# A change to a kernel

A Trainium2 kernel in raw Bass. Each change is traced through the code before it is run; then its result is given, and at the end why.

## The inputs

From the reference program:

~~~python
kernel_name = 'mk_conv_seq_d1_conv_nhwc128_r2_e515cf'
_drawn_inputs = setup_inputs
def setup_inputs(seed: int=0):
    np.random.seed(seed)
    _w = jnp.asarray
    def _rec_inputs():
        import jax
        import jax.numpy as jnp
        _gk = jax.random.key(seed)
        x = -0.0002928 + 1 * jax.random.normal(jax.random.fold_in(_gk, 1), (8, 32, 32, 64), jnp.float32)
        return x
    x = _rec_inputs()
    def _L0_conv_setup():
        import jax, jax.numpy as jnp
        import numpy as np
        GROUPS = 8
        EPS = 1e-05
        def group_norm(x, gamma, beta):
            B, H, W, C = x.shape
            g = GROUPS
            xg = x.reshape(B, H, W, g, C // g)
            mean = jnp.mean(xg, axis=(1, 2, 4), keepdims=True)
            var = jnp.var(xg, axis=(1, 2, 4), keepdims=True)
            xg = (xg - mean) / jnp.sqrt(var + EPS)
            return gamma * xg.reshape(B, H, W, C) + beta
        key = jax.random.key(seed)
        ks = jax.random.split(key, 6)
        B, H, W, C = (8, 32, 32, 64)
        s = 1.0 / np.sqrt(C)
        return {'x': jax.random.normal(ks[0], (B, H, W, C), jnp.float32), 'gamma': jnp.ones((C,), jnp.float32), 'beta': jnp.zeros((C,), jnp.float32), 'wq': jax.random.normal(ks[1], (C, C), jnp.float32) * s, 'bq': jnp.zeros((C,), jnp.float32), 'wk': jax.random.normal(ks[2], (C, C), jnp.float32) * s, 'bk': jnp.zeros((C,), jnp.float32), 'wv': jax.random.normal(ks[3], (C, C), jnp.float32) * s, 'bv': jnp.zeros((C,), jnp.float32), 'wp': jax.random.normal(ks[4], (C, C), jnp.float32) * s, 'bp': jnp.zeros((C,), jnp.float32)}
    _L0_conv_all = _L0_conv_setup()
    _L0_conv_in = {k: v for k, v in _L0_conv_all.items() if k in ('gamma', 'beta', 'wq', 'bq', 'wk', 'bk', 'wv', 'bv', 'wp', 'bp')}
    del _L0_conv_all
    return {'x': x, 'L0_conv_gamma': _L0_conv_in['gamma'], 'L0_conv_beta': _L0_conv_in['beta'], 'L0_conv_wq': _L0_conv_in['wq'], 'L0_conv_bq': _L0_conv_in['bq'], 'L0_conv_wk': _L0_conv_in['wk'], 'L0_conv_bk': _L0_conv_in['bk'], 'L0_conv_wv': _L0_conv_in['wv'], 'L0_conv_bv': _L0_conv_in['bv'], 'L0_conv_wp': _L0_conv_in['wp'], 'L0_conv_bp': _L0_conv_in['bp']}
def setup_inputs(seed=0):
    import zlib
    import numpy as np
    out = dict(_drawn_inputs(seed))
    spreads = {'L0_conv_gamma': (1.0, 0.2),
     'L0_conv_beta': (0.0, 0.1),
     'L0_conv_bq': (0.0, 0.562),
     'L0_conv_bk': (0.0, 0.8),
     'L0_conv_bv': (0.0, 0.1),
     'L0_conv_bp': (0.0, 0.1)}
    factors = {}
    for name, (base, spread) in spreads.items():
        noise = np.random.default_rng([zlib.crc32(name.encode()), seed]).standard_normal(out[name].shape)
        drawn = base * np.exp(spread * noise) if base else spread * noise
        out[name] = jnp.asarray(drawn.astype(out[name].dtype))
    for name, factor in factors.items():
        out[name] = (out[name] * factor).astype(out[name].dtype)
    return out
~~~

## The kernel

This version passes the check below. Parts that the changes do not touch are left out, as marked.

~~~python
import numpy as np
import concourse.bass as bass
from concourse import mybir
from contextlib import ExitStack
def attention_block(nc, x, bp, beta, packed_in, x_turned, out):
    fp32 = mybir.dt.float32
    fp32r = mybir.dt.float32r
    ALU = mybir.AluOpType
    ACT = mybir.ActivationFunctionType
    AX = mybir.AxisListType
    BATCH, HEIGHT, WIDTH, C = x.shape
    PIXELS = HEIGHT * WIDTH
    P = 128
    T = PIXELS // P
    HALF = PIXELS // 2
    PAIRS = T // 2
    DEN_TILES = 4
    ROWS = P // DEN_TILES
    SCALE = float(C) ** -0.5
    EPS = 1e-5
    RING = 3
    SUMS = T - 1
    DMA = 16
    COLUMNS = 5
    CONSTS = 2 * P + COLUMNS
    x_nat = x.rearrange("b h w c -> b (h w) c").rearrange("b (p t) c -> b p (t c)", p=P)
    out_nat = out.rearrange("b h w c -> b (h w) c").rearrange("b (p t) c -> b p (t c)", p=P)
    def in_all_partitions(v):
        return v.rearrange("(o c) -> o c", o=1).to_broadcast([P, C])
    ctx = ExitStack()
    with ctx:
        def sb(name, shape, dt=fp32):
            return ctx.enter_context(nc.sbuf_tensor(name, shape, dt))
        def ps(name, shape):
            return ctx.enter_context(nc.psum_tensor(name, shape, fp32))
        def sem(name):
            return ctx.enter_context(nc.semaphore(name))
# ... lines 38 to 61 left out
        residual = [sb(f"residual{z}", [P, T * C]) for z in range(BATCH)]
# ... lines 63 to 69 left out
        inv_den = sb("inv_den", [P, BATCH, T])
# ... lines 71 to 88 left out
        y_out = [sb(f"y_out{u}", [P, T * C]) for u in range(2)]
        scores = [ps(f"scores{u}", [P, PIXELS]) for u in range(2)]
# ... lines 91 to 98 left out
        max_placed = [sem(f"max_placed{u}") for u in range(2)]
        y_stored = [sem(f"y_stored{u}") for u in range(2)]
# ... lines 101 to 103 left out
        guard_done = sem("guard_done")
# ... lines 105 to 139 left out
        q_first_lo_done = sem("q_first_lo_done")
        q_lo_done = sem("q_lo_done")
        k_first_hi_done = sem("k_first_hi_done")
        k_hi_done = sem("k_hi_done")
        keys_done = sem("keys_done")
        first_step_done = sem("first_step_done")
        step_done = sem("step_done")
        first_lo_done = sem("first_lo_done")
        step_hi_done = sem("step_hi_done")
        step_lo_done = sem("step_lo_done")
        chunk_made = sem("chunk_made")
        max_done = sem("max_done")
        maxT_made = sem("maxT_made")
        maxT_copied = sem("maxT_copied")
        scores_made = sem("scores_made")
        exp_done = sem("exp_done")
        pv_done = sem("pv_done")
        attn_copied = sem("attn_copied")
        sum_done = sem("sum_done")
        last_sum_done = sem("last_sum_done")
        den_made = sem("den_made")
        den_copied = sem("den_copied")
        den_turned = sem("den_turned")
        inv_done = sem("inv_done")
        w_vp_s_done = sem("w_vp_s_done")
        y_made = sem("y_made")
        y_mul_done = sem("y_mul_done")
        y_done = sem("y_done")
        def pixels(ap):
            return ap.rearrange("p (t c) -> p t c", t=T)
        def per_channel(ap):
            return ap.unsqueeze(1).to_broadcast([P, T, C])
        def exists(b):
            return b < BATCH
        def flip_of(b, i):
            return (i + 1) % 2 if b == 0 else i % 2
        MEAN_ROW = slice(2 * P, 2 * P + C)
        GAIN_ROW = slice(2 * P + C, 3 * P)
        FIRST_GAIN_ROW = slice(3 * P, 3 * P + C)
        BIAS_ROW = slice(3 * P + C, 4 * P)
        LAST = BATCH - 1
        block = ctx.enter_context(nc.Block())
        @block.sync
        def _(sp):
            def load_turned(z):
                sp.dma_start(x_T[z][:, :], x_turned[z]).then_inc(xT_loaded[z], DMA)
            def load_x(z):
                sp.dma_start(values[z][:, :], x_nat[z]).then_inc(x_loaded[z], DMA)
            def place_max(p):
                sp.wait_ge(maxT_copied, p)
                if p <= 2:
                    sp.wait_ge(rows_cleared, 2)
                else:
                    sp.wait_ge(scores_made, T * (p - 1))
                for row in (0, C):
                    sp.dma_start(max_rows[p % 2][row:row + 1, :].bitcast(fp32).rearrange("o (t q) -> o t q", t=T),
                                 max_T[p % 2][:, :].bitcast(fp32)).then_inc(max_placed[p % 2], DMA)
            def store(b):
                sp.wait_ge(y_done, b + 1)
                sp.dma_start(out_nat[b], y_out[b % 2][:, :]).then_inc(y_stored[b % 2], DMA)
            load_turned(0)
            sp.dma_start(packed[:, 0:CONSTS], packed_in[:, 0:CONSTS]).then_inc(consts_loaded, DMA)
            load_turned(1)
            sp.dma_start(packed[:, CONSTS:], packed_in[:, CONSTS:]).then_inc(weights_loaded, DMA)
            for of, to in ((bp, bp_all), (beta, beta_all)):
                sp.dma_start(to[:, :], in_all_partitions(of)).then_inc(rows_loaded, DMA)
            load_x(0)
            load_turned(2)
            load_x(1)
            for z in range(3, BATCH):
                load_turned(z)
                load_x(z - 1)
            load_x(LAST)
            for b in range(LAST):
                place_max(b + 1)
                if b > 0:
                    store(b - 1)
            store(LAST - 1)
            for h in range(2):
                half = slice(h * HALF // 2, (h + 1) * HALF // 2)
                sp.wait_ge(y_done, LAST + PAIRS * (h + 1))
                sp.dma_start(out_nat[LAST][:, half], y_out[LAST % 2][:, half]).then_inc(last_stored, DMA)
            sp.wait_ge(y_stored[0], DMA * (BATCH // 2))
            sp.wait_ge(y_stored[1], DMA * (BATCH // 2 - 1))
            sp.wait_ge(last_stored, 2 * DMA)
        @block.gpsimd
        def _(pool):
            def rstd_of(z):
                pool.wait_ge(var_eps_done, z + 1)
                nc.gpsimd.tensor_tensor(rstd[:, z:z + 1], var_eps[:, z:z + 1], minus_half[:, :],
                                        ALU.pow).then_inc(rstd_done, 1)
            def first_steps(s):
                pool.wait_ge(keys_done, s + 1)
                nc.gpsimd.tensor_tensor(step[s][:, :], keys[s][:, P:HALF], keys[s][:, 0:HALF - P],
                                        ALU.subtract).then_inc(first_step_done, 1)
            def split_first(s):
                if s == 0:
                    pool.wait_ge(k_first_hi_done, 1)
                    pool.wait_ge(keys_done, 1)
                else:
                    pool.wait_ge(k_hi_done, s)
                if s >= RING:
                    pool.wait_ge(scores_made, T * (s - RING + 1))
                nc.gpsimd.tensor_tensor(first_lo[s % RING][:, :], keys[s % 2][:, 0:P],
                                        k_hi[s % RING][:, 0:P].bitcast(fp32), ALU.subtract).then_inc(first_lo_done, 1)
            def split_step(s):
                pool.wait_ge(step_hi_done, s + 1)
                nc.gpsimd.tensor_tensor(step_lo[s % RING][:, :], step[s % 2][:, :],
                                        step_hi[s % RING][:, :].bitcast(fp32), ALU.subtract).then_inc(step_lo_done, 1)
            def sum_probs(b, i):
                if i == 1:
                    pool.wait_ge(exp_done, T * b + 2)
                    if b >= 2:
                        pool.wait_ge(den_made, b - 1)
                    so_far = probs[0]
                else:
                    pool.wait_ge(exp_done, T * b + i + 1)
                    pool.wait_ge(sum_done, SUMS * b + i - 1)
                    so_far = prob_sum[b % 2]
                nc.gpsimd.tensor_tensor(prob_sum[b % 2][:, :], so_far[:, :], probs[i][:, :],
                                        ALU.add).then_inc(sum_done, 1)
            nc.gpsimd.memset(minus_half[:, :], -0.5).then_inc(half_done, 1)
            pool.wait_ge(half_done, 1)
            nc.gpsimd.memset(max_rows[0][:, :].bitcast(fp32), 0.0).then_inc(rows_cleared, 1)
            nc.gpsimd.memset(max_rows[1][:, :].bitcast(fp32), 0.0).then_inc(rows_cleared, 1)
            rstd_of(0)
            pool.wait_ge(rows_loaded, 2 * DMA)
            nc.gpsimd.tensor_tensor(beta_bp[:, :], beta_all[:, :], bp_all[:, :], ALU.add).then_inc(beta_bp_done, 1)
            rstd_of(1)
            first_steps(0)
# ... lines 270 to 291 left out
        def _(act):
            def sum_turned(z):
                act.wait_ge(xT_loaded[z], DMA)
                if z > 1:
                    act.wait_ge(sum_T_done, z - 1)
                nc.scalar.activation(unused[0][:, :], x_T[z][:, :], ACT.Copy,
                                     accum_out=sum_T[:, z:z + 1]).then_inc(sum_T_done, 1)
            def copy_mean(z):
                act.wait_ge(mean_made, z + 1)
                if z == 3:
                    act.wait_ge(var_eps_done, z)
                if z > 3:
                    act.wait_ge(den_made, z - 3)
                nc.scalar.copy(minus_mean[:, z:z + 1], misc[:, 2 * P:2 * P + 1]).then_inc(mean_done, 1)
            def sum_squares(z):
                if z < 2:
                    act.wait_ge(first_mean_done, z + 1)
                else:
                    act.wait_ge(mean_done, z - 1)
                if z > 0:
                    act.wait_ge(squares_done, z)
                nc.scalar.activation(unused[1][:, :], x_T[z][:, :], ACT.Square, bias=minus_mean[:, z:z + 1],
                                     accum_out=square_sum[:, z:z + 1]).then_inc(squares_done, 1)
            def gain_of(s):
                act.wait_ge(rstd_done, s + 1)
                nc.scalar.activation(gain_col[:, s:s + 1], rstd[:, s:s + 1], ACT.Identity,
                                     scale=gamma_col).then_inc(gain_done, 1)
            def round_q(s, x_half, made_in):
                half = slice(x_half * HALF, (x_half + 1) * HALF)
                if x_half == 0:
                    act.wait_ge(q_made, s + 1)
                nc.scalar.activation(q_hi[s % RING][:, half], made_in, ACT.Identity,
                                     bias=bias_q[:, 0:1]).then_inc(q_hi_done, 1)
            def copy_keys(s, made_in):
                act.wait_ge(k_made, s + 1)
                if s == 0:
                    act.wait_ge(k_first_hi_done, 1)
                if s >= 2:
                    act.wait_ge(first_lo_done, s - 1)
                nc.scalar.activation(keys[s % 2][:, :], made_in, ACT.Identity,
                                     bias=bias_k[:, 0:1]).then_inc(keys_done, 1)
            def round_k(s):
                act.wait_ge(keys_done, s + 1)
                nc.scalar.copy(k_hi[s % RING][:, :], keys[s % 2][:, :]).then_inc(k_hi_done, 1)
            def round_step(s):
                if s < 2:
                    act.wait_ge(first_step_done, s + 1)
                else:
                    act.wait_ge(step_done, s - 1)
                nc.scalar.copy(step_hi[s % RING][:, :], step[s % 2][:, :]).then_inc(step_hi_done, 1)
            def exp_tile(b, i):
                act.wait_ge(scores_made, T * b + i + 1)
                if b > 0:
                    act.wait_ge(pv_done, T * (b - 1) + i + 1)
                    act.wait_ge(sum_done, SUMS * (b - 1) + max(i, 1))
                nc.scalar.activation(probs[i][:, :], scores[flip_of(b, i)][:, :], ACT.Exp,
                                     scale=SCALE).then_inc(exp_done, 1)
            def copy_attn(b):
                act.wait_ge(pv_done, T * b + T)
                if b >= 2:
                    act.wait_ge(y_made, b - 1)
                nc.scalar.copy(attn_T[b % 2][:, :], attn[:, :]).then_inc(attn_copied, 1)
            def copy_den(b, made_in):
                act.wait_ge(den_made, b + 1)
                if b >= 2:
                    act.wait_ge(den_turned, b - 1)
                nc.scalar.copy(den_rows[b % 2][:, :], made_in[:, 0:PIXELS // DEN_TILES]).then_inc(den_copied, 1)
            def scale_w_vp(b):
                if b >= 2:
                    act.wait_ge(y_made, b - 1)
                if b == 0:
                    act.wait_ge(first_gain_done, 1)
                else:
                    act.wait_ge(gain_done, b)
                nc.scalar.activation(w_vp_s[b % 2][:, :], w_vp[:, :], ACT.Identity,
                                     scale=gain_col[:, b:b + 1]).then_inc(w_vp_s_done, 1)
            act.wait_ge(ones_done, 1)
            nc.scalar.activation(table_use[:, :], ones[:, 0:1], ACT.Exp)
            act.wait_ge(consts_loaded, DMA)
            nc.scalar.activation(minus_identity[:, :], identity, ACT.Identity, scale=-1.0).then_inc(minus_identity_done, 1)
            sum_squares(0)
            sum_turned(1)
# ... lines 374 to 397 left out
            nc.scalar.activation(xn[1][:, :], centred_T[:, :], ACT.Identity,
                                 scale=gain_col[:, 1:2]).then_inc(second_xn_done, 1)
            round_step(0)
            sum_turned(2)
# ... lines 402 to 407 left out
            for b in range(BATCH):
# ... lines 409 to 421 left out
                if exists(z):
                    copy_mean(z)
                if b == LAST:
                    scale_w_vp(b - 1)
                if b > 0:
                    copy_den(b - 1, misc)
                exp_tile(b, 4)
                if b == 0:
                    gain_of(s)
                if exists(z):
                    sum_squares(z)
                exp_tile(b, 5)
                if 0 < b < LAST:
                    scale_w_vp(b - 1)
                exp_tile(b, 6)
                exp_tile(b, 7)
                if exists(s):
                    round_q(s, 0, scores[1][:, 0:HALF])
                    copy_keys(s, scores[0][:, 0:HALF])
                    round_q(s, 1, scores[1][:, HALF:PIXELS])
                    round_k(s)
                    round_step(s)
            scale_w_vp(LAST)
            copy_den(LAST, wide)
            act.wait_ge(pv_done, T * BATCH)
            for h in range(2):
                half = slice(h * HALF // 2, (h + 1) * HALF // 2)
                nc.scalar.copy(attn_T[LAST % 2][:, half], attn[:, half]).then_inc(attn_copied, 1)
        @block.vector
        def _(dve):
            def add_eps(z, minus_variance):
                dve.wait_ge(var_made, z + 1)
                if z >= 3:
                    dve.wait_ge(maxT_made, z - 2)
                nc.vector.tensor_scalar(var_eps[:, z:z + 1], minus_variance, -1.0, EPS, ALU.mult,
                                        ALU.add).then_inc(var_eps_done, 1)
            def normalise(s):
                dve.wait_ge(gain_done, s)
                dve.wait_ge(mean_done, s - 1)
                dve.wait_ge(q_made, s - 1)
                dve.wait_ge(k_made, s - 1)
                nc.vector.tensor_scalar(xn[s % 2][:, :], x_T[s][:, :], minus_mean[:, s:s + 1], gain_col[:, s:s + 1],
                                        ALU.add, ALU.mult).then_inc(xn_done, 1)
            def centre(s):
                dve.wait_ge(x_loaded[s], DMA)
                if s == 0:
                    dve.wait_ge(first_mean_row_made, 1)
                else:
                    dve.wait_ge(rows_made, s)
                    if s >= 2:
                        dve.wait_ge(den_turned, s - 1)
                nc.vector.tensor_tensor(pixels(values[s][:, :]), pixels(values[s][:, :]), per_channel(misc[:, MEAN_ROW]),
                                        ALU.add).then_inc(centred_done, 1)
            def scale(s):
                dve.wait_ge(rows_made, max(s, 1))
                dve.wait_ge(centred_done, s + 1)
                gain_row = misc[:, FIRST_GAIN_ROW if s == 0 else GAIN_ROW]
                nc.vector.tensor_tensor(pixels(residual[s][:, :]), pixels(values[s][:, :]), per_channel(gain_row),
                                        ALU.mult).then_inc(scaled_done, 1)
            def add_bias(s):
                dve.wait_ge(scaled_done, s + 1)
                nc.vector.tensor_tensor(pixels(residual[s][:, :]), pixels(residual[s][:, :]),
                                        per_channel(misc[:, BIAS_ROW]), ALU.add).then_inc(residual_done, 1)
            def split_q(s, x_half, made_in):
                half = slice(x_half * HALF, (x_half + 1) * HALF)
                dve.wait_ge(q_hi_done, 2 * s + x_half + 1)
                nc.vector.scalar_tensor_tensor(q_lo[s % RING][:, half], made_in, bias_q[:, 0:1],
                                               q_hi[s % RING][:, half].bitcast(fp32), ALU.add,
                                               ALU.subtract).then_inc(q_lo_done, 1)
            def key_steps(s):
                dve.wait_ge(keys_done, s + 1)
                dve.wait_ge(step_lo_done, s - 1)
                nc.vector.scalar_tensor_tensor(step[s % 2][:, :], scores[0][:, P:HALF], bias_k[:, 0:1],
                                               keys[s % 2][:, 0:HALF - P], ALU.add,
                                               ALU.subtract).then_inc(step_done, 1)
            def reduce_chunk(p, j, made_in):
                if not exists(p):
                    return
                dve.wait_ge(chunk_made, T * p + j + 1)
                nc.vector.reduce_max(chunk_max[:, p, j:j + 1], made_in[:, :], AX.X).then_inc(max_done, 1)
            def copy_maxT(p):
                dve.wait_ge(maxT_made, p)
                if p >= 3:
                    dve.wait_ge(max_placed[p % 2], 2 * DMA * ((p - 1) // 2))
                nc.vector.tensor_copy(max_T[p % 2][:, :], misc[0:T, 0:P]).then_inc(maxT_copied, 1)
            def invert(b, made_in):
                dve.wait_ge(den_turned, b + 1)
                turned = made_in[:, 0:2 * P:ROWS].rearrange("p (k a c) -> p k a c", k=2, a=2)
                nc.vector.reciprocal(inv_den[:, b, :].rearrange("p (c k a) -> p k a c", c=2, k=2),
                                     turned).then_inc(inv_done, 1)
            def divide(b):
                dve.wait_ge(y_made, b + 1)
                dve.wait_ge(inv_done, b + 1)
                nc.vector.tensor_tensor(pixels(misc[:, :]), pixels(misc[:, :]),
                                        inv_den[:, b, :].unsqueeze(2).to_broadcast([P, T, C]),
                                        ALU.mult).then_inc(y_mul_done, 1)
            def finish(b):
                dve.wait_ge(y_mul_done, b + 1)
                dve.wait_ge(residual_done, b + 1)
                if b >= 2:
                    dve.wait_ge(y_stored[b % 2], DMA * (b // 2))
                nc.vector.tensor_tensor(y_out[b % 2][:, :], misc[:, :], residual[b][:, :],
                                        ALU.add).then_inc(y_done, 1)
            def sum_last(b, i):
                if i == 1:
                    dve.wait_ge(exp_done, T * b + 2)
                    dve.wait_ge(den_made, b - 1)
                    so_far = probs[0]
                else:
                    dve.wait_ge(exp_done, T * b + i + 1)
                    dve.wait_ge(last_sum_done, i - 1)
                    so_far = prob_sum[b % 2]
                nc.vector.tensor_tensor(prob_sum[b % 2][:, :], so_far[:, :], probs[i][:, :],
                                        ALU.add).then_inc(last_sum_done, 1)
            nc.vector.memset(ones[:, :], 1.0).then_inc(ones_done, 1)
            nc.vector.memset(minus_ones[:, :], -1.0).then_inc(minus_done, 1)
            nc.vector.memset(w_vp[:, :], 0.0).then_inc(zeros_done, 1)
            dve.wait_ge(minus_done, 1)
            nc.vector.tensor_copy(guard[:, :], minus_ones[:, :]).then_inc(guard_done, 1)
            dve.wait_ge(xT_loaded[0], DMA)
            nc.vector.reduce_sum(sum_T[:, 0:1], x_T[0][:, :], AX.X).then_inc(first_sum_done, 1)
            dve.wait_ge(mean_made, 1)
            nc.vector.tensor_copy(minus_mean[:, 0:1], attn[:, 0:1]).then_inc(first_mean_done, 1)
            add_eps(0, attn[:, 1:2])
            dve.wait_ge(consts_loaded, DMA)
            dve.wait_ge(rstd_done, 1)
            nc.vector.tensor_tensor(gain_col[:, 0:1], rstd[:, 0:1], gamma_col, ALU.mult).then_inc(first_gain_done, 1)
            dve.wait_ge(first_mean_done, 1)
            dve.wait_ge(first_gain_done, 1)
            nc.vector.tensor_scalar(xn[0][:, :], x_T[0][:, :], minus_mean[:, 0:1], gain_col[:, 0:1],
                                    ALU.add, ALU.mult).then_inc(first_xn_done, 1)
            dve.wait_ge(mean_made, 2)
            dve.wait_ge(biases_made, 1)
            nc.vector.tensor_copy(minus_mean[:, 1:2], wide[:, HALF + 2:HALF + 3]).then_inc(first_mean_done, 1)
            nc.vector.tensor_tensor(bias_q[:, :], wide[:, HALF:HALF + 1], bq_col, ALU.add).then_inc(bias_qk_done, 1)
            nc.vector.tensor_tensor(bias_k[:, :], wide[:, HALF + 1:HALF + 2], bk_col, ALU.add).then_inc(bias_qk_done, 1)
            dve.wait_ge(beta_bp_done, 1)
            dve.wait_ge(bias_out_made, 1)
            nc.vector.tensor_tensor(bias_out[:, :], wide[:, P:P + C], beta_bp[:, :], ALU.add).then_inc(bias_out_done, 1)
            dve.wait_ge(bias_qk_done, 2)
            dve.wait_ge(k_made, 1)
            nc.vector.tensor_scalar(k_hi[0][:, :], attn[:, :], bias_k[:, 0:1], None, ALU.add).then_inc(k_first_hi_done, 1)
            centre(0)
            add_eps(1, wide[:, HALF + 3:HALF + 4])
# ... lines 566 to 570 left out
            for b in range(LAST):
# ... lines 572 to 591 left out
                if b == 0:
                    scale(0)
                reduce_chunk(p, 5, wide)
                if b == 0:
                    add_bias(0)
                scale(p)
                reduce_chunk(p, 6, wide)
                add_bias(p)
                reduce_chunk(p, 7, wide)
                if exists(z):
                    add_eps(z, misc[:, 2 * P:2 * P + 1])
                copy_maxT(p)
                if exists(s):
                    split_q(s, 0, scores[1][:, 0:HALF])
                    key_steps(s)
                    split_q(s, 1, scores[1][:, HALF:PIXELS])
            b = LAST
            divide(b - 2)
            finish(b - 2)
            for i in range(1, 5):
                sum_last(b, i)
            invert(b - 1, misc)
            for i in range(5, T):
                sum_last(b, i)
            divide(b - 1)
            finish(b - 1)
            invert(b, wide[:, HALF:PIXELS])
            dve.wait_ge(inv_done, BATCH)
            dve.wait_ge(residual_done, BATCH)
            dve.wait_ge(y_stored[b % 2], DMA * (b // 2))
            for t in range(T):
                h, k = divmod(t, PAIRS)
                dve.wait_ge(y_made, b + 1 + h)
                nc.vector.scalar_tensor_tensor(y_out[b % 2][:, t * C:(t + 1) * C],
                                               scores[0][:, h * HALF + k * C:h * HALF + (k + 1) * C], inv_den[:, b, t:t + 1],
                                               residual[b][:, t * C:(t + 1) * C], ALU.mult, ALU.add).then_inc(y_done, 1)
        @block.tensor
        def _(pe):
            def column_halves():
                return slice(0, C), slice(C, P)
            def group_mean(z, to):
                for cols in column_halves():
                    product = nc.tensor.matmul(to[cols, :], minus_mean_of_group[:, cols], sum_T[:, z:z + 1], start=True,
                                               stop=True)
                product.then_inc(mean_made, 1)
            def group_variance(z, to):
                for cols in column_halves():
                    product = nc.tensor.matmul(to[cols, :], minus_mean_of_group[:, cols], square_sum[:, z:z + 1],
                                               start=True, stop=True)
                product.then_inc(var_made, 1)
            def in_row(col, to):
                return nc.tensor.matmul(to, col.to_broadcast([C, P]), identity[0:C, 0:C], start=True, stop=True)
            def rows_of(p):
                if p == 1:
                    in_row(gain_col[0:C, 0:1], misc[:, FIRST_GAIN_ROW])
                in_row(minus_mean[0:C, p:p + 1], misc[:, MEAN_ROW])
                in_row(gain_col[0:C, p:p + 1], misc[:, GAIN_ROW])
                nc.tensor.matmul(misc[:, BIAS_ROW], identity[0:C, 0:1].to_broadcast([C, P]), bias_out[0:C, :], start=True,
                                 stop=True).then_inc(rows_made, 1)
            def project_k(s, to):
                for cols in column_halves():
                    product = nc.tensor.matmul(to[cols, :], wk2[:, cols], xn[s % 2][:, :], start=True, stop=True)
                product.then_inc(k_made, 1)
            def project_q(s, to):
                for x_half in range(2):
                    rows = slice(x_half * C, (x_half + 1) * C)
                    product = nc.tensor.matmul(to[x_half], wq2[rows, :], xn[s % 2][rows, :], start=True, stop=True)
                product.then_inc(q_made, 1)
            def max_chunk(p, j, to):
                chunk = slice(j * P, (j + 1) * P)
                for r in range(2):
                    rows, half = slice(r * C, (r + 1) * C), slice(r * HALF, (r + 1) * HALF)
                    product = nc.tensor.matmul(to[:, half], q_hi[p % RING][rows, chunk], k_hi[p % RING][rows, :],
                                               start=True, stop=True)
                product.then_inc(chunk_made, 1)
            def next_max_chunk(p, j):
                if not exists(p):
                    return
                if j == 0:
                    pe.wait_ge(q_hi_done, 2 * p + 2)
                    pe.wait_ge(k_hi_done, p)
                pe.wait_ge(max_done, T * p + j)
                max_chunk(p, j, wide)
            def transpose_max(p):
                pe.wait_ge(max_done, T * p + T)
                nc.tensor.matmul(misc[0:T, 0:P], chunk_max[:, p, :], identity, start=True,
                                 stop=True).then_inc(maxT_made, 1)
            def score_terms(b, i, terms, final):
                tt, flip = i // 2, flip_of(b, i)
                u = b % RING
                for x_half, r, term in [(x, x ^ flip, term) for term in terms for x in range(2)]:
                    rows, half = slice(r * C, (r + 1) * C), slice(x_half * HALF, (x_half + 1) * HALF)
                    queries = (q_hi[u], q_hi[u], q_lo[u], max_rows[b % 2])[term]
                    if tt == 0:
                        weights = (k_hi[u][rows, 0:P], first_lo[u][rows, :], k_hi[u][rows, 0:P], guard[rows, :])[term]
                    else:
                        tile = slice((tt - 1) * P, tt * P)
                        weights = (step_hi[u][rows, tile], step_lo[u][rows, tile], step_hi[u][rows, tile])[term]
                    product = nc.tensor.matmul(scores[flip][:, half], weights, queries[rows, half],
                                               start=(tt == 0 and term == 0), stop=(final and term == terms[-1]),
                                               skip_group_check=True)
                if final:
                    product.then_inc(scores_made, 1)
            def subtract_first_max(i, chunks):
                for j in chunks:
                    pe.wait_ge(max_done, j + 1)
                    product = nc.tensor.matmul(scores[flip_of(0, i)][:, j * P:(j + 1) * P],
                                               chunk_max[:, 0, j:j + 1].to_broadcast([P, P]), minus_identity[:, :],
                                               start=False, stop=(j == T - 1), skip_group_check=True)
                    if j == T - 1:
                        product.then_inc(scores_made, 1)
            def buffer_free(b, i):
                p = b + 1
                if i >= 2:
                    pe.wait_ge(exp_done, T * b + i - 1)
                elif b == 1:
                    pe.wait_ge(exp_done, T)
                else:
                    pe.wait_ge(exp_done, T * b + i - 1)
                if i == 0 and exists(p):
                    pe.wait_ge(keys_done, p + 1)
                    pe.wait_ge(step_done, p - 1)
                if i == 1 and exists(p):
                    pe.wait_ge(q_lo_done, 2 * p)
            def first_tiles(b):
                pe.wait_ge(first_lo_done, b + 1)
                pe.wait_ge(q_lo_done, 2 * b)
                if b == 1:
                    pe.wait_ge(guard_done, 1)
                buffer_free(b, 0)
                score_terms(b, 0, (0, 1, 2), False)
                pe.wait_ge(max_placed[b % 2], 2 * DMA * ((b + 1) // 2))
                score_terms(b, 0, (3,), True)
                buffer_free(b, 1)
                score_terms(b, 1, (0, 1, 2, 3), True)
            def next_tile(b, i):
                if i == 2:
                    pe.wait_ge(step_lo_done, b + 1)
                buffer_free(b, i)
                score_terms(b, i, (0, 1, 2), True)
            def weigh_values(b, i):
                tt, flip = i // 2, flip_of(b, i)
                pe.wait_ge(exp_done, T * b + i + 1)
                if i == 0:
                    pe.wait_ge(centred_done, b + 1)
                    if b > 0:
                        pe.wait_ge(attn_copied, b)
                    else:
                        pe.wait_ge(q_lo_done, 1)
                for x_half in range(2):
                    t = 2 * tt + (x_half ^ flip)
                    product = nc.tensor.matmul(attn[x_half * C:(x_half + 1) * C, :], values[b][:, t * C:(t + 1) * C],
                                               probs[i][:, x_half * HALF:(x_half + 1) * HALF], start=(i == 0),
                                               stop=(i == T - 1), skip_group_check=True)
                product.then_inc(pv_done, 1)
            def denominators(b, term, to):
                n = PIXELS // DEN_TILES
                for g in range(DEN_TILES):
                    product = nc.tensor.matmul(to[g * ROWS:(g + 1) * ROWS, 0:n], ones[:, 0:ROWS],
                                               term[:, g * n:(g + 1) * n], start=True, stop=True)
                product.then_inc(den_made, 1)
            def turn_denominators(b, to):
                pe.wait_ge(den_copied, b + 1)
                for k in range(2):
                    turned = nc.tensor.transpose(to[:, k * P:(k + 1) * P], den_rows[b % 2][:, k * P:(k + 1) * P], identity)
                turned.then_inc(den_turned, 1)
            def project_outcome(b):
                pe.wait_ge(attn_copied, b + 1)
                pe.wait_ge(w_vp_s_done, b + 1)
                for tt in range(PAIRS):
                    for cols in column_halves():
                        queries = slice(tt * P + cols.start, tt * P + cols.stop)
                        product = nc.tensor.matmul(misc[cols, tt * P:(tt + 1) * P], attn_T[b % 2][:, queries],
                                                   w_vp_s[b % 2][:, :], start=True, stop=True)
                product.then_inc(y_made, 1)
            def keep_warm(to, products):
                for _ in range(products):
                    nc.tensor.matmul(to[:, 0:P], ones[:, :], ones[:, :], start=True, stop=True)
            pe.wait_ge(ones_done, 1)
            keep_warm(scores[1], 6)
            pe.wait_ge(consts_loaded, DMA)
            pe.wait_ge(first_sum_done, 1)
            group_mean(0, attn[:, 0:1])
# ... lines 775 to 779 left out
            group_variance(0, attn[:, 1:2])
            pe.wait_ge(weights_loaded, DMA)
            for rows in column_halves():
                nc.tensor.matmul(wide[rows, 0:C], w_v_turned, w_p, start=True, stop=True)
            nc.tensor.matmul(wide[:, HALF:HALF + 1], wq2[0:C, :], beta_col[0:C, :], start=True, stop=True)
            nc.tensor.matmul(wide[:, HALF + 1:HALF + 2], wk2, beta_col, start=True, stop=True).then_inc(biases_made, 1)
            pe.wait_ge(sum_T_done, 1)
            group_mean(1, wide[:, HALF + 2:HALF + 3])
            pe.wait_ge(w_vp_done, 2)
            nc.tensor.matmul(wide[:, P:P + C], beta_col[0:C, :].to_broadcast([C, P]), w_vp[0:C, 0:C], start=True, stop=False)
            nc.tensor.matmul(wide[:, P:P + C], bv_col[0:C, :].to_broadcast([C, P]), w_p, start=False,
                             stop=True).then_inc(bias_out_made, 1)
            pe.wait_ge(var_eps_done, 1)
            pe.wait_ge(first_xn_done, 1)
# ... lines 794 to 811 left out
            pe.wait_ge(max_done, 3)
            max_chunk(0, 4, scores[0])
            pe.wait_ge(max_done, 4)
            max_chunk(0, 5, wide)
            pe.wait_ge(second_xn_done, 1)
            pe.wait_ge(keys_done, 1)
            project_k(1, attn[:, :])
            pe.wait_ge(max_done, 5)
            max_chunk(0, 6, scores[0])
            pe.wait_ge(q_first_done, 2)
            pe.wait_ge(q_first_lo_done, 2)
            pe.wait_ge(first_lo_done, 1)
            score_terms(0, 0, (0, 1, 2), False)
            pe.wait_ge(sum_T_done, 2)
            pe.wait_ge(centred_done, 1)
            group_mean(2, misc[:, 2 * P:2 * P + 1])
            pe.wait_ge(max_done, 6)
            max_chunk(0, 7, wide)
            pe.wait_ge(keys_done, 2)
            pe.wait_ge(mean_done, 1)
            project_q(1, (attn[:, :], misc[:, :]))
            pe.wait_ge(minus_identity_done, 1)
            subtract_first_max(0, range(0, 8))
            score_terms(0, 1, (0, 1, 2), False)
            next_max_chunk(1, 0)
            subtract_first_max(1, range(0, 8))
            for b in range(LAST):
                p, s, z = b + 1, b + 2, b + 3
                if b > 0:
                    next_max_chunk(p, 0)
                    first_tiles(b)
                next_max_chunk(p, 1)
                next_tile(b, 2)
                next_tile(b, 3)
                next_max_chunk(p, 2)
                weigh_values(b, 0)
                weigh_values(b, 1)
                if b == 0:
                    pe.wait_ge(q_lo_done, 2)
                elif b == 1:
                    pe.wait_ge(var_eps_done, 4)
                    pe.wait_ge(maxT_copied, 1)
                else:
                    pe.wait_ge(y_done, b - 1)
                if exists(z):
                    pe.wait_ge(sum_T_done, z)
                    group_mean(z, misc[:, 2 * P:2 * P + 1])
                if b == 0:
                    pe.wait_ge(squares_done, 3)
                    group_variance(2, misc[:, 2 * P + 1:2 * P + 2])
                if b > 0:
                    pe.wait_ge(sum_done, SUMS * b)
                    denominators(b - 1, prob_sum[(b - 1) % 2], misc)
                next_max_chunk(p, 3)
                next_tile(b, 4)
# ... lines 867 to 869 left out
                    pe.wait_ge(mean_done, z - 1)
                if b == 0:
                    pe.wait_ge(bias_out_done, 1)
                    pe.wait_ge(var_eps_done, 3)
                else:
                    pe.wait_ge(den_copied, b)
                pe.wait_ge(gain_done, p)
                rows_of(p)
                if b > 0:
                    turn_denominators(b - 1, misc)
                weigh_values(b, 2)
                weigh_values(b, 3)
                next_max_chunk(p, 5)
                next_tile(b, 6)
                next_tile(b, 7)
                next_max_chunk(p, 6)
                weigh_values(b, 4)
                weigh_values(b, 5)
                next_max_chunk(p, 7)
                if exists(s):
                    pe.wait_ge(xn_done, s - 1)
                    pe.wait_ge(exp_done, T * b + T)
                    project_q(s, (scores[1][:, 0:HALF], scores[1][:, HALF:PIXELS]))
                    project_k(s, scores[0][:, 0:HALF])
                pe.wait_ge(residual_done, p + 1)
                if b > 0:
                    pe.wait_ge(inv_done, b)
                if exists(z):
                    pe.wait_ge(squares_done, z + 1)
                    group_variance(z, misc[:, 2 * P:2 * P + 1])
                transpose_max(p)
                weigh_values(b, 6)
                weigh_values(b, 7)
                if b > 0:
                    pe.wait_ge(maxT_copied, p)
                    if exists(z):
                        pe.wait_ge(var_eps_done, z + 1)
                    project_outcome(b - 1)
            b = LAST
            first_tiles(b)
            next_tile(b, 2)
            next_tile(b, 3)
            weigh_values(b, 0)
            pe.wait_ge(y_done, b - 1)
            pe.wait_ge(sum_done, SUMS * b)
            denominators(b - 1, prob_sum[(b - 1) % 2], misc)
            next_tile(b, 4)
            next_tile(b, 5)
            weigh_values(b, 1)
            weigh_values(b, 2)
            turn_denominators(b - 1, misc)
            next_tile(b, 6)
            next_tile(b, 7)
            weigh_values(b, 3)
            weigh_values(b, 4)
            weigh_values(b, 5)
            pe.wait_ge(inv_done, b)
            project_outcome(b - 1)
            pe.wait_ge(last_sum_done, SUMS)
            denominators(b, prob_sum[b % 2], wide)
            weigh_values(b, 6)
            weigh_values(b, 7)
            turn_denominators(b, wide[:, HALF:PIXELS])
            pe.wait_ge(w_vp_s_done, b + 1)
            for h in range(2):
                pe.wait_ge(attn_copied, b + 1 + h)
                for k in range(2):
                    tt = 2 * h + k
                    product = nc.tensor.matmul(scores[0][:, h * HALF + k * P:h * HALF + (k + 1) * P],
                                               attn_T[b % 2][:, tt * P:(tt + 1) * P], w_vp_s[b % 2][:, :], start=True,
                                               stop=True)
                product.then_inc(y_made, 1)
def kernel(**inputs):
    import numpy as _np
    import concourse.bacc as _bacc
    from concourse import mybir as _mybir
    from concourse.bass_utils import run_bass_kernel_spmd as _run
    nc = _bacc.Bacc("TRN2", target_bir_lowering=False, num_devices=1)
    of = {name.removeprefix("L0_conv_"): _np.ascontiguousarray(a) for name, a in inputs.items()}
    channels = of["x"].shape[-1]
    identity = _np.eye(2 * channels, dtype=_np.float32)
    wq_four = _np.concatenate([_np.concatenate([of["wq"], of["wq"]], axis=1)] * 2)
    nothing = _np.zeros_like(of["wk"])
    wk_blocks = _np.concatenate([_np.concatenate([of["wk"], nothing], axis=1),
                                 _np.concatenate([nothing, of["wk"]], axis=1)])
    group = _np.arange(2 * channels) % channels // 8
    share = -1.0 / (of["x"].shape[1] * of["x"].shape[2] * 8)
    minus_mean_of_group = _np.where(group[:, None] == group[None, :], share, 0.0).astype(_np.float32)
    turned = _np.concatenate([of["wv"].T, of["wp"]], axis=1)
    columns = [_np.concatenate([of[name], of[name]])[:, None] for name in ("gamma", "beta", "bq", "bk", "bv")]
    of["packed"] = _np.concatenate([identity, minus_mean_of_group] + columns
                                   + [wq_four, wk_blocks, _np.concatenate([turned, turned])], axis=1)
    images, pixels = of["x"].shape[0], of["x"].shape[1] * of["x"].shape[2]
    of["x_turned"] = _np.ascontiguousarray(
        of["x"].reshape(images, 2 * channels, pixels // (4 * channels), 2, channels).transpose(0, 3, 4, 2, 1)
    ).reshape(images, 2 * channels, pixels // 2)
    arrays, args = {}, []
    for name in ("x", "bp", "beta", "packed", "x_turned"):
        arrays[f"in_{name}_dram"] = of[name]
        args.append(nc.dram_tensor(f"in_{name}_dram", of[name].shape, _mybir.dt.from_np(of[name].dtype),
                                   kind="ExternalInput").ap())
    shape = of["x"].shape
    out = nc.dram_tensor("out_0_dram", shape, _mybir.dt.float32, kind="ExternalOutput").ap()
    attention_block(nc, *args, out)
    r = _run(nc, [arrays], core_ids=[0])
    return r.results[0]["out_0_dram"]
~~~

## The check

Each version is built for the chip and then run in the instruction-level simulator with its race detector on. The run must end, and the outputs must be finite and agree with the reference within bounds. A version can fail by a data race, a semaphore race, a deadlock, NaN or inf, wrong values, a read of memory that it has not written, or a refusal by the build. The simulator fills memory that was never written with NaN and refuses most reads of bytes that still belong to an earlier tile.

## Change 1, to the kernel above

~~~diff
--- before.py
+++ after.py
@@ -165,6 +165,8 @@
         y_made = sem("y_made")
         y_mul_done = sem("y_mul_done")
         y_done = sem("y_done")
+        y_scaled = sem("y_scaled")
+        last_y_made = sem("last_y_made")
         def pixels(ap):
             return ap.rearrange("p (t c) -> p t c", t=T)
         def per_channel(ap):
@@ -173,6 +175,8 @@
             return b < BATCH
         def flip_of(b, i):
             return (i + 1) % 2 if b == 0 else i % 2
+        def last_outcome(tt):
+            return scores[tt // 2][:, tt % 2 * HALF:tt % 2 * HALF + P]
         MEAN_ROW = slice(2 * P, 2 * P + C)
         GAIN_ROW = slice(2 * P + C, 3 * P)
         FIRST_GAIN_ROW = slice(3 * P, 3 * P + C)
@@ -447,6 +451,12 @@
             for h in range(2):
                 half = slice(h * HALF // 2, (h + 1) * HALF // 2)
                 nc.scalar.copy(attn_T[LAST % 2][:, half], attn[:, half]).then_inc(attn_copied, 1)
+            act.wait_ge(inv_done, BATCH)
+            for t in range(PAIRS, T):
+                act.wait_ge(last_y_made, t // 2 + 1)
+                nc.scalar.activation(y_out[LAST % 2][:, t * C:(t + 1) * C],
+                                     last_outcome(t // 2)[:, t % 2 * C:(t % 2 + 1) * C],
+                                     ACT.Identity, scale=inv_den[:, LAST, t:t + 1]).then_inc(y_scaled, 1)
         @block.vector
         def _(dve):
             def add_eps(z, minus_variance):
@@ -619,12 +629,15 @@
             dve.wait_ge(inv_done, BATCH)
             dve.wait_ge(residual_done, BATCH)
             dve.wait_ge(y_stored[b % 2], DMA * (b // 2))
-            for t in range(T):
-                h, k = divmod(t, PAIRS)
-                dve.wait_ge(y_made, b + 1 + h)
+            for t in range(PAIRS):
+                dve.wait_ge(last_y_made, t // 2 + 1)
                 nc.vector.scalar_tensor_tensor(y_out[b % 2][:, t * C:(t + 1) * C],
-                                               scores[0][:, h * HALF + k * C:h * HALF + (k + 1) * C], inv_den[:, b, t:t + 1],
+                                               last_outcome(t // 2)[:, t % 2 * C:(t % 2 + 1) * C], inv_den[:, b, t:t + 1],
                                                residual[b][:, t * C:(t + 1) * C], ALU.mult, ALU.add).then_inc(y_done, 1)
+            late = slice(PAIRS * C, T * C)
+            dve.wait_ge(y_scaled, T - PAIRS)
+            nc.vector.tensor_tensor(y_out[b % 2][:, late], y_out[b % 2][:, late], residual[b][:, late],
+                                    ALU.add).then_inc(y_done, PAIRS)
         @block.tensor
         def _(pe):
             def column_halves():
@@ -713,17 +726,18 @@
                     pe.wait_ge(step_done, p - 1)
                 if i == 1 and exists(p):
                     pe.wait_ge(q_lo_done, 2 * p)
-            def first_tiles(b):
-                pe.wait_ge(first_lo_done, b + 1)
-                pe.wait_ge(q_lo_done, 2 * b)
-                if b == 1:
-                    pe.wait_ge(guard_done, 1)
-                buffer_free(b, 0)
-                score_terms(b, 0, (0, 1, 2), False)
-                pe.wait_ge(max_placed[b % 2], 2 * DMA * ((b + 1) // 2))
-                score_terms(b, 0, (3,), True)
-                buffer_free(b, 1)
-                score_terms(b, 1, (0, 1, 2, 3), True)
+            def start_tile(b, i):
+                if i == 0:
+                    pe.wait_ge(first_lo_done, b + 1)
+                    pe.wait_ge(q_lo_done, 2 * b)
+                buffer_free(b, i)
+                score_terms(b, i, (0, 1, 2), False)
+            def subtract_max(b, i):
+                if i == 0:
+                    if b == 1:
+                        pe.wait_ge(guard_done, 1)
+                    pe.wait_ge(max_placed[b % 2], 2 * DMA * ((b + 1) // 2))
+                score_terms(b, i, (3,), True)
             def next_tile(b, i):
                 if i == 2:
                     pe.wait_ge(step_lo_done, b + 1)
@@ -839,7 +853,9 @@
                 p, s, z = b + 1, b + 2, b + 3
                 if b > 0:
                     next_max_chunk(p, 0)
-                    first_tiles(b)
+                    for i in range(2):
+                        start_tile(b, i)
+                        subtract_max(b, i)
                 next_max_chunk(p, 1)
                 next_tile(b, 2)
                 next_tile(b, 3)
@@ -891,6 +907,9 @@
                     pe.wait_ge(exp_done, T * b + T)
                     project_q(s, (scores[1][:, 0:HALF], scores[1][:, HALF:PIXELS]))
                     project_k(s, scores[0][:, 0:HALF])
+                if p == LAST:
+                    start_tile(p, 0)
+                    start_tile(p, 1)
                 pe.wait_ge(residual_done, p + 1)
                 if b > 0:
                     pe.wait_ge(inv_done, b)
@@ -906,7 +925,8 @@
                         pe.wait_ge(var_eps_done, z + 1)
                     project_outcome(b - 1)
             b = LAST
-            first_tiles(b)
+            subtract_max(b, 0)
+            subtract_max(b, 1)
             next_tile(b, 2)
             next_tile(b, 3)
             weigh_values(b, 0)
@@ -935,10 +955,10 @@
                 pe.wait_ge(attn_copied, b + 1 + h)
                 for k in range(2):
                     tt = 2 * h + k
-                    product = nc.tensor.matmul(scores[0][:, h * HALF + k * P:h * HALF + (k + 1) * P],
+                    product = nc.tensor.matmul(last_outcome(tt),
                                                attn_T[b % 2][:, tt * P:(tt + 1) * P], w_vp_s[b % 2][:, :], start=True,
                                                stop=True)
-                product.then_inc(y_made, 1)
+                    product.then_inc(last_y_made, 1)
 def kernel(**inputs):
     import numpy as _np
     import concourse.bacc as _bacc
~~~

### Trace

1. The hunks, in order:
   - Two semaphores are added, `y_scaled` and `last_y_made`.
   - `last_outcome(tt)` is added. It gives `scores[0]` columns 0:128 and 512:640 for tt 0 and 1, and the same columns of `scores[1]` for tt 2 and 3.
   - The scalar queue's tail gains four activations. They read `scores[1]` and `inv_den` and write `y_out[1]` columns 256:512, counted by `y_scaled`.
   - The vector tail now handles t = 0..3, followed by one add over the late half that raises `y_done` by 4.
   - `first_tiles` is split into `start_tile` and `subtract_max`.
   - The loop b = 1..6 calls the two in turn.
   - At b = 6 (`p == LAST`), `start_tile(7, 0)` and `start_tile(7, 1)` are issued early.
   - The last image starts with `subtract_max` only.
   - The final products go to `last_outcome(tt)`, each raising `last_y_made`.

2. Numbers: BATCH 8, T 8, PAIRS 4, C 64, HALF 512, LAST 7, SUMS 7. A half of a scores buffer is 512 fp32, or 2 KiB, which is one bank. The four last outcomes therefore lie in four different banks.

3. Do the split tiles keep b = 1..6 the same? `start_tile(b,0)` waits on `first_lo_done` and `q_lo_done`, then calls `buffer_free(b,0)`. `subtract_max(b,0)` waits on `guard_done` when b is 1, and on `max_placed`, before term 3 reads `guard` and `max_rows`. For i = 1, terms 0-2 and then term 3 follow with only `final` differing. `if final: product.then_inc(scores_made, 1)` still fires once per tile. `start=(tt == 0 and term == 0)` is false for term 3, so it accumulates. The order and counts are unchanged.

4. Are the scores buffers free for the early start of image 7? `flip_of(7,0)` is 0, and `buffer_free(7,0)` waits `exp_done` >= 55. The last reader of `scores[0]` is exp_tile(6,6), which is increment 6*8+7 = 55. Tile 1 uses `scores[1]` and waits 56, the increment of exp_tile(6,7). Since `exists(8)` is false, no other wait applies. Both match.

5. Could anything clear the partial sums between the early start and term 3? The products issued in between are `transpose_max(7)`, `weigh_values(6,6)`, `weigh_values(6,7)` and `project_outcome(5)`. They write `misc` and `attn`. At b = 6, s = 8 and z = 9 do not exist, so `project_q`, `project_k` and `group_variance` are not issued. The Trainium skill's PSUM page says that a first matmul clears written bits only in the 2 KiB bank it writes. The scores banks are untouched, and the accumulation survives.

6. Does the early start close a cycle? It needs exp 55 and 56, which need `scores_made` 56 (tile (6,7), already issued), `pv_done` up to 8*5+8 = 48, and `sum_done` up to 7*5+7 = 42, all from image 5. `q_lo_done` 14 comes from the two `split_q(7, ...)` calls in vector pass b = 5. `first_lo_done` 8 comes from `split_first(7)`, which waits `k_hi_done` 7 and `scores_made` 8*(7-3+1) = 40. None needs `transpose_max(7)`, which is behind the early start. The Pool calls are partly left out, but the image-7 operands are already needed at the start of pass 7. No cycle shows in the printed lines.

7. Maximum rows for image 7: `place_max(7)` waits `maxT_copied` 7 and `scores_made` 48. The early tiles do not raise `scores_made`. `subtract_max(7,0)` waits `max_placed[1]` >= 2*16*4 = 128, from p = 1, 3, 5, 7. Closed.

8. Final products: the first pair waits `attn_copied` 8, behind `pv_done` 64, so every exp has finished reading both scores buffers. tt 0, 1, 2, 3 raise `last_y_made` to 1, 2, 3, 4. Vector waits 1, 1, 2, 2 for t = 0..3. Scalar waits 3, 3, 4, 4 for t = 4..7. Each reader's bank is complete when it is read, and no later product writes it. The column `t % 2 * C` picks the same half of the 128-column product as the old address did. No bank collision and no wrong index.

9. Do waits on `y_made` still have their increments? It now ends at 7, from `project_outcome(0..6)`. The highest remaining wait is `divide(6)`, at 7. The former 8 and 9 were waited on only by the replaced vector loop.

10. Store counts: `y_done` is 7 after `finish(6)`, 11 after the four vector operations, and 15 after the add with `then_inc(y_done, PAIRS)`. Sync waits 7+4 = 11 and 7+8 = 15. The first DMA reads columns 0:256 while the late half is written in 256:512, so they are disjoint. The skill's overview speaks of compute semaphores incrementing by 1. An increment of 4 is unusual against that line, and whether the builder refuses it is not settled by the printed code.

11. Operands of the new activations: source `scores[1]` in PSUM, scale `inv_den[:, 7, t:t+1]` of shape [128,1], output fp32 SBUF. ScalarE may read PSUM and take a pointer scale. `inv_done` >= 8 covers the write by `invert(7, ...)`. The late add waits `y_scaled` 4, so it reads all four written slices.

12. Is `y_out[1]` free when scalar writes it? Its previous content is image 5. `finish(5)` wrote it, and `store(5)` reads the whole buffer: `sp.dma_start(out_nat[b], y_out[b % 2][:, :]).then_inc(y_stored[b % 2], DMA)`. Stores 1, 3 and 5 bring `y_stored[1]` to 48. Vector holds its own writes with `dve.wait_ge(y_stored[b % 2], DMA * (b // 2))`, i.e. 48. The new scalar block prints only `act.wait_ge(inv_done, BATCH)` and `act.wait_ge(last_y_made, ...)`.

13. Does `inv_done` 8 carry the store's completion? The vector order is `finish(6)`, `invert(7)`, the waits on `inv_done` and `residual_done`, then the wait for `y_stored[1]` 48. `invert(7)` precedes that wait. Before it, `finish(6)` waits `y_stored[0]` 48 (the other buffer), and `finish(5)` waits only `y_stored[1]` 32, i.e. stores 1 and 3. So `inv_done` does not carry it.

14. Does `last_y_made` or another chain carry it? The tensor queue waits `y_done` 6, which says that `finish(5)` wrote the buffer, not that the DMA read it. Its wait on `max_placed[1]` 128 concerns `place_max(7)`, which Sync issues before `store(5)`. The final products wait on `attn_copied` and `w_vp_s_done`, from scalar work that waits on tensor and gain counts. Sync's only `y_stored` waits are at its end. The DMA page of the skill says that only the full completion increment shows a DMA is done. No printed chain to the scalar write contains it. Scalar lines 409 to 421 are left out, but the diff adds nothing there.

15. In time, `store(5)` probably ends well before the tail. The race detector still sees a DMA read and a scalar write of `y_out[1]` columns 256:512 with no order between them. The later vector wait cannot order a scalar write that has no dependence on it.

16. Weighing: the early tiles, banks, indices and counts hold. The increment of 4 is a small build doubt. The unordered overwrite of `y_out[1]` by the scalar queue against `store(5)` lacks an ordering edge on every schedule and ranks first. The forecast is a data race.

Verdict before the run: it fails with a data race (chance of passing: 10 in 100).

### Result

The version failed with a data race.

~~~text
RaceCondition: Single-core race (core 0)
WRITE(y_out1) without proper synchronization with prior op READ(y_out1) that updates y_stored1 to 48, but this WRITE only waited on y_stored1 >= 32. The prior op is SDMA packets on HWDGE queue of SP (qSPDynamicHW) engines 0,1,2,3,4,5,6,7,8,9,10,11,12,13,14,15 (#39 on engine 0).
Prior Instruction I-111 :  SP DMACopy wait:S[y_done]>=6 out=[dt.float32@out_0_dram_set+327680:[[512, 128], [1, 512]]] in=[dt.float32@y_out1_set:[[512, 128], [1, 512]]] queue=qSPDynamicHW mode=Copy oob_is_err=True cce_op=AluOpType.bypass single_packet=False ant_dge_precooked=True  update:S[y_stored1]+=16
Current Instruction I-816 : ACT Activation wait:S[last_y_made]>=3 out=[dt.float32@y_out1_set+256:[[512, 128], [1, 64]]] in=[dt.float32@scores1_set:[[1024, 128], [1, 64]], 0, dt.float32@inv_den_set+60:[[64, 128], [1, 1]], 0] func=ActivationFunctionType.Identity  update:S[y_scaled]++1
~~~

## Trying a fix

Steps 12 to 14 found this fault: I-111 is `store(5)`, which reads `y_out1` and brings `y_stored1` to 48, and I-816 is the first scalar activation, covered only to 32. The scalar queue needs its own wait for 48, placed before its loop over late tiles.

~~~diff
--- before.py
+++ after.py
@@ -453,4 +453,5 @@
                 nc.scalar.copy(attn_T[LAST % 2][:, half], attn[:, half]).then_inc(attn_copied, 1)
             act.wait_ge(inv_done, BATCH)
+            act.wait_ge(y_stored[LAST % 2], DMA * (LAST // 2))
             for t in range(PAIRS, T):
                 act.wait_ge(last_y_made, t // 2 + 1)
~~~

`LAST // 2` is 3, so the wait asks for 48, reached by stores 1, 3 and 5 only; image 7 raises `last_stored` instead. `store(5)` needs `y_done` 6 from `finish(5)`, which needs nothing of the scalar tail, so no cycle arises. All four late writes follow the wait. What remains is the increment of 4 on `y_done`, which the build has evidently accepted, and a hidden fault in the scores buffers or a left-out line. Chance of passing: 88 in 100.

The patched version passed the check.

The run confirms that the wait for 48 removes the race and that no deadlock or wrong value follows; the patched version was not run on a chip. It is a cure, and it adds no more than the missing edge. "The scalar queue needs its own wait" is too strong: the vector queue's wait for 48, moved ahead of `invert(7)`, would be carried by `inv_done` 8. That form was not run.

## Why change 1 failed

The Trainium skill's DMA page says that only the full completion increment shows that all of a DMA's data has landed. So an engine that overwrites a buffer must be ordered after the DMA that reads it, and being ordered after that DMA's full increment does this. Before the change, the vector queue's `dve.wait_ge(y_stored[b % 2], DMA * (b // 2))` stood ahead of every final write. Change 1 moved half of those writes to another queue without it.

On a chip the order is equally missing, and a late store would send image 7's values to image 5. The store is issued far earlier, so whether it ever overlaps is not run.

The trace in hindsight. The forecast was right, by the real cause. Steps 12 to 14 decided it and hold. The recounts agree: `exp_done` 55 and 56, `max_placed[1]` 128, `scores_made` 40 and 48, `y_done` 7, 11 and 15.

The patched version keeps `then_inc(y_done, PAIRS)` and passes, so step 10's doubt about an increment of 4 is settled for this build and simulator; the chip is not run. It also keeps the early tiles of step 6, which rested partly on left-out Pool lines, and shows no deadlock. Step 15's "probably ends well before the tail" is an estimate that no run measures.

To carry over. When part of a buffer's writes moves to another engine, list every wait that guarded the old writes, including the one for an earlier DMA read of that buffer. Each of those orders that the moved writes still need must reach the new engine, for example by a wait of its own or through a semaphore that is raised after an engine has made that wait, not before.
